# A change to a kernel

A Trainium2 kernel in raw Bass. Each change is traced through the code before it is run; then its result is given, and at the end why.

## The inputs

From the reference program:

~~~python
kernel_name = 'mk_sandwich_d1_jaxref_r4_39c34b'
_drawn_inputs = setup_inputs
def setup_inputs(seed: int=0):
    np.random.seed(seed)
    _w = jnp.asarray
    def _L0_attn_setup():
        import jax, jax.numpy as jnp
        import numpy as np
        B, S, D = (1, 1024, 256)
        H, KVH = (16, 4)
        DH = D // H
        GROUPS = H // KVH
        SCALE = DH ** (-0.5)
        key = jax.random.key(seed)
        ks = jax.random.split(key, 5)
        std = D ** (-0.5)
        return {'x': jax.random.normal(ks[0], (B, S, D), dtype=jnp.float32), 'Wq': jax.random.normal(ks[1], (D, D), dtype=jnp.float32) * std, 'Wk': jax.random.normal(ks[2], (KVH * DH, D), dtype=jnp.float32) * std, 'Wv': jax.random.normal(ks[3], (KVH * DH, D), dtype=jnp.float32) * std, 'Wo': jax.random.normal(ks[4], (D, D), dtype=jnp.float32) * std}
    _L0_attn_in = _L0_attn_setup()
    def _L0_ffn_setup():
        import jax, jax.numpy as jnp
        import numpy as np
        R = 64
        key = jax.random.key(seed)
        k1, k2, k3 = jax.random.split(key, 3)
        B, S, D_IN, D_OUT = (8, 1024, 256, 256)
        x = jax.random.normal(k1, (B, S, D_IN), dtype=jnp.float32)
        weight = jax.random.normal(k2, (D_OUT, D_IN), dtype=jnp.float32) * (1.0 / np.sqrt(D_IN))
        disha = jax.random.normal(k3, (R, D_OUT), dtype=jnp.float32) * 0.01
        return {'x': x, 'weight': weight, 'disha': disha}
    _L0_ffn_in = _L0_ffn_setup()
    _d = {'L0_attn_x': _L0_attn_in['x'], 'L0_attn_Wq': _L0_attn_in['Wq'], 'L0_attn_Wk': _L0_attn_in['Wk'], 'L0_attn_Wv': _L0_attn_in['Wv'], 'L0_attn_Wo': _L0_attn_in['Wo'], 'L0_ffn_weight': _L0_ffn_in['weight'], 'L0_ffn_disha': _L0_ffn_in['disha']}
    _x0 = _d['L0_attn_x']
    _d['L0_attn_x'] = jax.random.normal(jax.random.fold_in(jax.random.key(seed), 1), (16, 512, 256), dtype=_x0.dtype)
    del _x0
    return _d
def setup_inputs(seed=0):
    import zlib
    import numpy as np
    out = dict(_drawn_inputs(seed))
    spreads = {}
    factors = {}
    for name, (base, spread) in spreads.items():
        noise = np.random.default_rng([zlib.crc32(name.encode()), seed]).standard_normal(out[name].shape)
        drawn = base * np.exp(spread * noise) if base else spread * noise
        out[name] = jnp.asarray(drawn.astype(out[name].dtype))
    for name, factor in factors.items():
        out[name] = (out[name] * factor).astype(out[name].dtype)
    return out
~~~

## The kernel

This version passes the check below. Parts that the changes do not touch are left out, as marked.

~~~python
import concourse.bass as bass
from concourse import mybir
from contextlib import ExitStack
def sandwich_kernel(nc, x, wq, wk, wv, wo, wf, disha, out):
    F32, BF16 = mybir.dt.float32, mybir.dt.bfloat16
    ALU = mybir.AluOpType
    ACT = mybir.ActivationFunctionType
    AX = mybir.AxisListType
    B, S, D = x.shape
    H, DH, P = 16, 16, 128
    KVH = wk.shape[0] // DH
    HG = H // KVH
    R = disha.shape[0]
    NT = S // P
    NC = D // P
# ... lines 16 to 22 left out
    KM = KR + 3
    ST = 10
    P1 = 11
    P1S = 3
# ... lines 27 to 29 left out
    with ctx:
        def sb(name, shape, dt=F32):
            return ctx.enter_context(nc.sbuf_tensor(name, shape, dt))
        def sem(name):
            return ctx.enter_context(nc.semaphore(name))
# ... lines 35 to 44 left out
        identf = sb("identf", [P, P])
        identb = sb("identb", [P, P], BF16)
        causal = sb("causal", [P, P], BF16)
        powexp = sb("powexp", [P, NT])
        x_ln = sb("x_ln", [P, NT, D])
        xhat = sb("xhat", [P, NT, D])
        xT = sb("xT", [P, NC, S])
# ... lines 52 to 64 stand in the diff
        zc = sb("zc", [P, 64])
        rc = sb("rc", [P, 64])
        r_dram = nc.dram_tensor("r_scratch", (HG, KVH * S), F32, kind="Internal").ap()
        rrep = sb("rrep", [P, NC, S])
        oraw = sb("oraw", [P, NC, S])
# ... lines 70 to 72 left out
        x2hat = sb("x2hat", [P, NT, D])
        x2T = sb("x2T", [P, NC, S])
# ... lines 75 to 88 left out
        ln1, ln2, ln3, ln4 = Norm(1), Norm(2), Norm(3), Norm(4)
        bias4 = sb("bias4", [P, NT])
        ps_st = [ctx.enter_context(nc.psum_tensor(f"ps_st{i}", [P, S], F32)) for i in range(2)]
        ps_p1 = [ctx.enter_context(nc.psum_tensor(f"ps_p1{i}", [P, S], F32)) for i in range(P1S)]
        ps_pv = ctx.enter_context(nc.psum_tensor("ps_pv", [P, S], F32))
        ps_w = [ctx.enter_context(nc.psum_tensor(f"ps_w{i}", [P, S], F32)) for i in range(2)]
        w_loaded = sem("w_loaded")
        const_zeroed = sem("const_zeroed")
        const_ready = sem("const_ready")
        wo_permuted = sem("wo_permuted")
        w_transposed = sem("w_transposed")
        w_ready = sem("w_ready")
        x_ln_loaded = sem("x_ln_loaded")
        x_res_loaded = sem("x_res_loaded")
        xhat_ready = sem("xhat_ready")
        xT_in_psum = sem("xT_in_psum")
# ... lines 105 to 111 stand in the diff
        k_stacked = sem("k_stacked")
        q_stacked = sem("q_stacked")
        v_in_psum = sem("v_in_psum")
        v_ready = sem("v_ready")
# ... lines 116 to 120 left out
        m_split = sem("m_split")
        mT_in_psum = sem("mT_in_psum")
        mT_ready = sem("mT_ready")
# ... lines 124 to 128 left out
        oT_evacuated = sem("oT_evacuated")
# ... lines 130 to 136 left out
        tsum_ready = sem("tsum_ready")
        x2hat_ready = sem("x2hat_ready")
        x2T_in_psum = sem("x2T_in_psum")
        x2T_ready = sem("x2T_ready")
        f_in_psum = sem("f_in_psum")
        osum_ready = sem("osum_ready")
# ... lines 143 to 151 left out
            for b in range(end, B):
                step(b, b % 2, b + 1 < B, True)
# ... lines 154 to 165 stand in the diff
            sp.dma_start(x_ln[:], x_v[0]).then_inc(x_ln_loaded, 16)
            sp.dma_start(wq_sb[:], wq.rearrange("(c p) i -> p c i", p=P)).then_inc(w_loaded, 16)
            sp.dma_start(wkv_sb[0:64, :], wk).then_inc(w_loaded, 16)
            sp.dma_start(wkv_sb[64:128, :], wv).then_inc(w_loaded, 16)
            sp.dma_start(wo_sb[:], wo.rearrange("(c p) i -> p c i", p=P)).then_inc(w_loaded, 16)
            sp.dma_start(wf_sb[:], wf.rearrange("(c p) i -> p c i", p=P)).then_inc(w_loaded, 16)
            sp.dma_start(dish2[0:R, :], disha).then_inc(w_loaded, 16)
            sp.dma_start(dish2[R:2 * R, :], disha).then_inc(w_loaded, 16)
            def stack_k(d, par):
                sp.wait_ge(lo_ready, 3 * d + 1)
                for n, part in enumerate(K_PART):
                    sp.dma_start(KS[DH * n:DH * (n + 1), par, :, :],
                                 k_split[:, part, :]).then_inc(k_stacked, 16)
# ... lines 179 to 183 left out
            def stack_m(n, g, par):
                sp.wait_ge(mT_ready, n + 1)
                sp.dma_start(QS[KR:KM, par, HG * g:HG * (g + 1), :].rearrange("p h (t q) -> p (h t) q", q=P),
                             mT_sb[:, g % 2, :]).then_inc(m_stacked, 16)
            def gather_o(d, par):
                sp.wait_ge(oT_evacuated, 4 * d + 4)
                sp.dma_start(zc[:], OT[DH:P:2 * DH, par, :, :].rearrange("p g t -> p (g t)")).then_inc(z_gathered, 16)
                for c in range(HG):
                    sp.dma_start(oraw[64 * (c % 2):64 * (c % 2) + 64, c // 2, :],
                                 OT[32 * c:32 * c + DH, par, :, :]).then_inc(o_gathered, 16)
            def row_r(d):
                sp.wait_ge(recip_done, d + 1)
                sp.dma_start(r_dram.rearrange("c (k e) -> (c k) e", e=64), rc[:]).then_inc(r_rowed, 16)
            def spread_r(d):
                sp.wait_ge(r_rowed, 16 * (d + 1))
                for c in range(HG):
                    sp.dma_start(rrep[64 * (c % 2):64 * (c % 2) + 64, c // 2, :],
                                 r_dram[c].unsqueeze(0).broadcast_to([DH, KVH * S])).then_inc(r_spread, 16)
            def store_out(d, h):
# ... lines 203 to 209 stand in the diff
                sp.dma_start(x_ln[:], x_v[d]).then_inc(x_ln_loaded, 16)
            load_x_ln(1)
            stack_k(0, 0)
            stack_q(0, 0)
            stack_m(0, 0, 0)
# ... lines 215 to 229 stand in the diff
                if nxt:
                    stack_m(4 * b + 4, 0, 1 - par)
                if prev:
# ... lines 233 to 241 left out
            sp.wait_ge(out_stored[0], 16 * B)
            sp.wait_ge(out_stored[1], 16 * B)
# ... lines 244 to 250 stand in the diff
                        nc.tensor.transpose(ps_p1[0][:, D * c + P * o:D * c + P * (o + 1)],
                                            wq_sb[:, o, P * c:P * (c + 1)], identf[:])
                for c in range(NC):
                    nc.tensor.transpose(ps_p1[1][:, P * c:P * (c + 1)],
                                        wkv_sb[:, P * c:P * (c + 1)], identf[:]).then_inc(w_transposed, 1)
# ... lines 256 to 260 left out
                for c in range(NC):
                    for o in range(2):
                        last = nc.tensor.transpose(ps_w[1][:, D * c + P * o:D * c + P * (o + 1)],
                                                   wf_sb[:, o, P * c:P * (c + 1)], identf[:])
                last.then_inc(w_transposed, 1)
            def transpose_x(d, c):
                pe.wait_ge(xhat_ready, d + 1)
                for t in range(NT):
                    last = nc.tensor.transpose(ps_w[c][:, P * t:P * (t + 1)], xhat[:, t, P * c:P * (c + 1)], identf[:])
                last.then_inc(xT_in_psum, 1)
            def project(bank, weights):
                for c in range(NC):
                    last = nc.tensor.matmul(ps_w[bank][:], weights(c), xT[:, c, :], start=(c == 0), stop=(c == NC - 1))
                last.then_inc(qkv_in_psum, 1)
            def project_kv(d):
                pe.wait_ge(xT_ready, 2 * d + 2)
                project(0, lambda c: wkvT[:, c, :])
# ... lines 278 to 294 stand in the diff
                per = P1 * KVH
                if tile == 0:
# ... lines 297 to 299 left out
                if at >= P1S:
                    pe.wait_ge(p1_reduced, per * d + at - P1S + 1)
                elif not (isinstance(d, int) and d == 0):
                    before = max(i for i in range(per) if i % P1S == at)
                    pe.wait_ge(p1_reduced, per * d + before + 1 - per)
                ps = ps_p1[at % P1S]
                if tile < 8:
                    qt, h = 3 - tile // HG, tile % HG
                    heads, n = [h], P * (qt + 1)
                elif tile < 10:
# ... lines 310 to 312 left out
                for i, h in enumerate(heads):
                    nc.tensor.matmul(ps[:, n * i:n * (i + 1)], QS[0:KR, par, HG * g + h, P * qt:P * (qt + 1)],
                                     KS[0:KR, par, g, 0:n], start=(i == 0), stop=False, skip_group_check=True)
                k = len(heads)
# ... lines 317 to 332 stand in the diff
                    pe.wait_ge(m_stacked, 16 * (4 * b + g + 1))
                if not (isinstance(b, int) and b == 0 and at < 2):
                    pe.wait_ge(exp_done, ST * KVH * b + at - 1)
                ps = ps_st[t % 2]
                if t < HG:
                    last = nc.tensor.matmul(ps[:], KS[0:KM, par, g, 0:P], QS[0:KM, par, HG * g + t, :],
                                            start=True, stop=True)
                elif t < 2 * HG:
# ... lines 341 to 343 left out
                    last = nc.tensor.matmul(ps[:, 0:P], KS[0:KM, par, g, 3 * P:S], QS[0:KM, par, h, 3 * P:S],
                                            start=True, stop=True)
                else:
                    h = HG * g + 2 * (t - 2 * HG)
# ... lines 348 to 358 stand in the diff
                    lo = {0: 0, 1: P, 3: 0, 2: 2 * P * (h % 2)}[kt]
                    width = S - P * kt
                    last = nc.tensor.matmul(ps_pv[32 * h:32 * (h + 1), P * kt:S], V1[:, par, kt, g, :],
                                            PT[:, slot, lo:lo + width], start=(kt == 0), stop=(kt == 2),
                                            tile_position=(0, 32 * h), skip_group_check=True)
                if kt == 2:
                    last.then_inc(pv_done, 1)
            def out_project(d, h):
                if h == 0:
                    pe.wait_ge(o_normed, 2 * d + 2)
                for t in range(2):
                    for c in range(NC):
                        last = nc.tensor.matmul(ps_w[h][:, D * t:D * (t + 1)],
# ... lines 372 to 385 stand in the diff
                                                x2T[:, c, P * (2 * h + t):P * (2 * h + t + 1)], wfT[:, c, :],
                                                start=(c == 0), stop=(c == NC - 1), skip_group_check=True)
                last.then_inc(f_in_psum, 1)
            transpose_weights()
            pe.wait_ge(w_ready, 4)
            for c in range(NC):
                transpose_x(0, c)
            project_kv(0)
            project_q0(0)
            project_q1(0)
# ... lines 396 to 404 stand in the diff
                for g in range(KVH):
                    n = n0 + g
                    for t in range(ST):
                        st_tile(b, g, t, par)
                        for ahead, pg, tile in p1_at(g, t):
                            if ahead == 0 or nxt:
                                p1_tile(b + ahead, pg, tile, par if ahead == 0 else 1 - par)
                        if not (first and g == 0):
                            if t == 1:
                                pv(n - 1, (g - 1) % KVH, par if g else 1 - par, 1)
# ... lines 415 to 470 stand in the diff
                pv(KVH * B - 1, last_g, last_par, kt)
# ... lines 472 to 481 stand in the diff
                act.wait_ge(xT_in_psum, 2 * d + c + 1)
                nc.scalar.copy(xT[:, c, :], ps_w[c][:]).then_inc(xT_ready, 1)
            def split_hi_k(d):
# ... lines 485 to 492 stand in the diff
                    act.wait_ge(q_stacked, 16 * len(Q_PART) * d)
                nc.scalar.mul(q_split[:, HI, half, :], ps_w[1 - half][:], SCALE).then_inc(hi_ready, 1)
# ... lines 495 to 506 stand in the diff
                    act.wait_ge(pv_done, 4 * b + g - 1)
                nc.scalar.activation(PT[:, ST * (g % 2) + t, :], ps_st[t % 2][:], ACT.Exp).then_inc(exp_done, 1)
            def copy_oT(n, g, par, d):
                act.wait_ge(pv_done, n + 1)
                if g == 0 and not (isinstance(d, int) and d < 2):
                    act.wait_ge(z_gathered, 16 * (d - 1))
                    act.wait_ge(o_gathered, 64 * (d - 1))
                nc.scalar.copy(OT[:, par, g, :], ps_pv[:]).then_inc(oT_evacuated, 1)
            def apply_ln3(d, h):
                act.wait_ge(ln3.shift_done, 2 * d + h + 1)
                for t in (2 * h, 2 * h + 1):
# ... lines 518 to 526 stand in the diff
                    act.wait_ge(out_stored[h], 16 * d)
                for t in (2 * h, 2 * h + 1):
                    last = nc.scalar.activation(outb[:, t, :], osum[:, t, :], ACT.Identity, bias=bias4[:, t:t + 1])
                last.then_inc(out_ready, 1)
            act.wait_ge(w_ready, 4)
# ... lines 532 to 538 left out
            def step(b, par, nxt, prev):
                n0 = 4 * b
                first = isinstance(b, int) and b == 0
                for g in range(KVH):
                    for t in range(ST):
# ... lines 544 to 574 stand in the diff
            over_batches(act, step)
            copy_oT(KVH * B - 1, KVH - 1, (B - 1) % 2, B - 1)
            apply_ln3(B - 1, 0)
            apply_ln3(B - 1, 1)
            copy_x2T(B - 1, 0)
            copy_x2T(B - 1, 1)
            finish_out(B - 1, 0)
            finish_out(B - 1, 1)
# ... lines 583 to 588 stand in the diff
            def permute_wo():
                dve.wait_ge(w_loaded, 16 * 7)
                for o in range(2):
                    for cc in range(NC):
                        src = wo_sb[:, o, :].rearrange("p (g c d) -> p c d g", g=KVH, c=HG)[:, 2 * cc:2 * cc + 2, :, :]
                        dst = wo_perm[:, o, P * cc:P * (cc + 1)].rearrange("p (c d g) -> p c d g", c=2, d=DH)
                        last = nc.vector.tensor_copy(dst, src)
                last.then_inc(wo_permuted, 1)
            def lay_out_weights():
# ... lines 598 to 603 left out
                for c in range(NC):
                    nc.vector.tensor_copy(wkvT[:, c, 0:64].rearrange("p (d g) -> p d g", d=DH),
                                          ps_p1[1][:, P * c:P * c + 64].rearrange("p (g d) -> p d g", g=KVH))
                    last = nc.vector.tensor_copy(wkvT[:, c, 64:P], ps_p1[1][:, P * c + 64:P * (c + 1)])
# ... lines 608 to 612 left out
            def stats(ln, src, tiles, done):
                for t in tiles:
                    last = nc.vector.bn_stats(ln.stats[:, t, :], src(t))
                last.then_inc(ln.stats_done, 1)
            def aggregate(ln, tiles, done):
# ... lines 618 to 620 left out
                for t in tiles:
                    last = nc.vector.bn_aggr(ln.mv[:, t, :], ln.stats[:, t, :])
# ... lines 623 to 628 left out
            def ln1_stats(d):
                dve.wait_ge(x_ln_loaded, 16 * (d + 1))
                stats(ln1, lambda t: x_ln[:, t, :], range(NT), d)
                aggregate(ln1, range(NT), d)
            def ln1_apply(d):
                dve.wait_ge(ln1.rstd_done, d + 1)
                if not (isinstance(d, int) and d == 0):
                    dve.wait_ge(xT_in_psum, 2 * d)
                for t in range(NT):
                    last = nc.vector.tensor_scalar(xhat[:, t, :], x_ln[:, t, :], ln1.mv[:, t, 0:1],
                                                   ln1.rstd[:, t:t + 1], ALU.subtract, ALU.mult)
                last.then_inc(xhat_ready, 1)
# ... lines 641 to 647 stand in the diff
                if not (isinstance(d, int) and d == 0):
                    dve.wait_ge(lo_ready, 3 * d + i - 2)
                nc.vector.scalar_tensor_tensor(resid[0:rows, i, :], ps[0:rows, :], scale, part(HI),
                                               ALU.mult, ALU.subtract).then_inc(resid_ready, 1)
                dve.wait_ge(resid_ready, 3 * d + i + 1)
                nc.vector.tensor_copy(part(MID), resid[0:rows, i, :]).then_inc(mid_ready, 1)
            def p1_reduce(d, g, tile):
                at = P1 * g + tile
                n = 4 * d + g
                if tile == 0 and not (isinstance(d, int) and d == 0 and g < 2):
                    dve.wait_ge(m_split, n - 1)
                dve.wait_ge(p1_in_psum, P1 * n + tile + 1)
                ps = ps_p1[at % P1S]
# ... lines 661 to 679 left out
            def ln2_apply(d, h):
# ... lines 681 to 685 left out
                for t in (2 * h, 2 * h + 1):
                    last = nc.vector.scalar_tensor_tensor(tsum[:, t, :], ps_w[h][:, D * (t % 2):D * (t % 2 + 1)],
# ... lines 688 to 694 left out
            def ln4_stats(d, h):
                dve.wait_ge(f_in_psum, 2 * d + h + 1)
                stats(ln4, lambda t: ps_w[h][:, D * (t % 2):D * (t % 2 + 1)], (2 * h, 2 * h + 1), 2 * d + h)
                aggregate(ln4, (2 * h, 2 * h + 1), 2 * d + h)
            def ln4_apply(d, h):
# ... lines 700 to 703 left out
                for t in range(a, b):
                    last = nc.vector.scalar_tensor_tensor(osum[:, t, :], ps_w[h][:, D * (t % 2):D * (t % 2 + 1)],
                                                          ln4.rstd[:, t:t + 1], tsum[:, t, :], ALU.mult, ALU.add)
                last.then_inc(osum_ready, 1)
                shift(ln4, h, 2 * d + h)
                dve.wait_ge(ln4.shift_done, 2 * d + h + 1)
                dve.wait_ge(osum_ready, 2 * d + h + 3)
                nc.vector.tensor_tensor(bias4[:, a:b], ln4.shift[:, a:b], ln2.shift[:, a:b],
                                        ALU.add).then_inc(bias4_ready, 1)
            dve.sem_inc(osum_ready, 2)
            constants()
            permute_wo()
            ln1_stats(0)
            ln1_apply(0)
# ... lines 718 to 727 stand in the diff
                        for ahead, pg, tile in p1_at(g, t):
# ... lines 729 to 744 stand in the diff
                            if (g, t) == (1, 9):
                                ln2_stats(b - 1, 0)
# ... lines 747 to 753 left out
                                ln3_stats(b - 1, 1)
                            if (g, t) == (2, 4):
# ... lines 756 to 768 stand in the diff
            for h in range(2):
# ... lines 770 to 780 left out
        def _(pool):
            def constants():
                nc.gpsimd.memset(identf[:], 0.0).then_inc(const_zeroed, 1)
                nc.gpsimd.memset(identb[:], 0.0).then_inc(const_zeroed, 1)
                nc.gpsimd.memset(causal[:], 0.0).then_inc(const_zeroed, 1)
                pool.wait_ge(const_zeroed, 3)
                for m in (identf, identb):
                    nc.gpsimd.affine_select(out=m[:], in_=m[:], compare_op=ALU.not_equal, fill=1.0, base=0,
                                            pattern=[[-1, P]], channel_multiplier=1).then_inc(const_ready, 1)
                nc.gpsimd.affine_select(out=causal[:], in_=causal[:], compare_op=ALU.is_ge, fill=NEG, base=0,
                                        pattern=[[-1, P]], channel_multiplier=1).then_inc(const_ready, 1)
# ... lines 792 to 798 stand in the diff
                pool.wait_ge(ln.eps_done, done + 1)
                nc.gpsimd.tensor_tensor(ln.rstd[:, a:b], ln.veps[:, a:b], powexp[:, a:b],
                                        ALU.pow).then_inc(ln.rstd_done, 1)
            def split_lo(d, i):
                pool.wait_ge(mid_ready, 3 * d + i + 1)
                rows = 64 if i == 0 else P
                part = (lambda p: k_split[:, p, :]) if i == 0 else (lambda p: q_split[:, p, i - 1, :])
# ... lines 806 to 812 stand in the diff
                m = mneg[:, g % 2, :]
                nc.gpsimd.tensor_copy(msplit[:, HI, :], m).then_inc(m_hi, 1)
# ... lines 815 to 821 stand in the diff
                nc.gpsimd.tensor_tensor(msplit[:, LO, :], mres[:], msplit[:, MID, :], ALU.subtract).then_inc(m_split, 1)
            def mask(n, g, kind):
# ... lines 824 to 830 stand in the diff
                    v, blocks = v[:, :, 0:P], HG
# ... lines 832 to 838 left out
            def norm_o(d, par):
# ... lines 840 to 843 left out
                for c in range(NC):
                    nc.gpsimd.tensor_tensor(oT[:, c, :], oraw[:, c, :], rrep[:, c, :],
                                            ALU.mult).then_inc(o_normed, 1)
            constants()
# ... lines 848 to 882 stand in the diff
                rstd(ln2, (2 * h, 2 * h + 2), 2 * (B - 1) + h)
            for h in range(2):
                rstd(ln3, (2 * h, 2 * h + 2), 2 * (B - 1) + h)
# ... lines 886 to 888 left out
def kernel(**inputs):
# ... lines 890 to 894 left out
    for name in _INS:
        a = np.ascontiguousarray(inputs[name])
        arrays[name] = a
        args.append(nc.dram_tensor(name, a.shape, mybir.dt.from_np(a.dtype), kind="ExternalInput").ap())
# ... lines 899 to 902 left out
~~~

## The check

Each version is built for the chip and then run in the instruction-level simulator with its race detector on. The run must end, and the outputs must be finite and agree with the reference within bounds. A version can fail by a data race, a semaphore race, a deadlock, NaN or inf, wrong values, a read of memory that it has not written, or a refusal by the build. The simulator fills memory that was never written with NaN and refuses most reads of bytes that still belong to an earlier tile. The race detector takes semaphore waits and drains, with what follows from them, as order. Queue order serves between TensorE's matmuls and transposes, except in the row-tile case below; on another engine it does not order a compute instruction's write after an earlier compute instruction's read, whatever the distance. It also counts as data races, when nothing orders them, two engines on one PSUM bank and 32-partition quadrant, reads included; two matmuls from different row tiles of one tiling mode into one bank and quadrant; and two Pool instructions in which different Q7 cores both read or both write the same 16 partitions, the cores being counted from each operand's start partition. A wait on an engine's compute instruction covers its earlier compute instructions. Most reads of SBUF or PSUM bytes last written under another tensor's name are refused, padding included.

## Change 1, to the kernel above

~~~diff
--- before.py
+++ after.py
@@ -52,13 +52,13 @@
         q_split = sb("q_split", [P, 3, 2, S], BF16)
         k_split = sb("k_split", [64, 3, S], BF16)
         resid = sb("resid", [P, 3, S])
-        vT_sb = sb("vT_sb", [P, S])
+        kvT_sb = sb("kvT_sb", [P, S])
         QS = sb("QS", [P, 2, H, S], BF16)
         KS = sb("KS", [P, 2, KVH, S], BF16)
         V1 = sb("V1", [P, 2, NT, KVH, 2 * DH])
         mneg = sb("mneg", [P, 2, H])
         mres = sb("mres", [P, H])
-        msplit = sb("msplit", [P, 3, H], BF16)
+        msplit = sb("msplit", [P, P // H, H], BF16)
         mT_sb = sb("mT_sb", [3 * H, 2, P], BF16)
         PT = sb("PT", [P, 2 * ST, S])
         OT = sb("OT", [P, 2, KVH, S])
@@ -105,7 +105,7 @@
         xT_ready = sem("xT_ready")
         qkv_in_psum = sem("qkv_in_psum")
         hi_ready = sem("hi_ready")
-        vT_ready = sem("vT_ready")
+        kvT_ready = sem("kvT_ready")
         resid_ready = sem("resid_ready")
         mid_ready = sem("mid_ready")
         lo_ready = sem("lo_ready")
@@ -154,12 +154,14 @@
         def worked_out(eng, count):
             return count if isinstance(count, int) else eng.snap(eng.to_reg(count))
         def p1_at(g, t):
-            tiles = [(1, 7), (1, 8), (1, 9)] if t < 3 else [(2, t - 3)]
-            ahead, tile = tiles[t] if t < 3 else tiles[0]
-            found = [((g + ahead) // KVH, (g + ahead) % KVH, tile)]
-            if t == 2:
-                found.append(((g + ahead) // KVH, (g + ahead) % KVH, P1 - 1))
-            return found
+            tiles = [t] if t < ST - 1 else [t, P1 - 1]
+            return [((g + 2) // KVH, (g + 2) % KVH, tile) for tile in tiles]
+        PV0_AT = 7
+        Y_AT = [(1, 8), (1, 9)]
+        X2T_AT = [(2, 7), (2, 9)]
+        FFN_AT = [(3, 0), (3, 2)]
+        MT_AT = 4
+        mT_psum = ps_pv[:, 0:P // 2].bitcast(BF16)
         block = ctx.enter_context(nc.Block())
         @block.sync
         def _(sp):
@@ -203,7 +205,8 @@
                 sp.wait_ge(out_ready, 2 * d + h + 1)
                 sp.dma_start(out_v[d][:, 2 * h:2 * h + 2, :], outb[:, 2 * h:2 * h + 2, :]).then_inc(out_stored[h], 16)
             def load_x_res(d):
-                sp.wait_ge(tsum_ready, 2 * d)
+                if not (isinstance(d, int) and d == 0):
+                    sp.wait_ge(tsum_ready, 2 * d)
                 sp.dma_start(x_res[:], x_v[d]).then_inc(x_res_loaded, 16)
             def load_x_ln(d):
                 sp.wait_ge(xhat_ready, d)
@@ -215,15 +218,18 @@
             def step(b, par, nxt, prev):
                 if prev:
                     load_x_res(b - 1)
+                if not isinstance(b, int) or b + 2 < B:
+                    load_x_ln(b + 2)
+                if prev:
                     gather_o(b - 1, 1 - par)
+                stack_m(4 * b + 1, 1, par)
+                if prev:
                     row_r(b - 1)
-                stack_m(4 * b + 1, 1, par)
+                if nxt:
+                    stack_k(b + 1, 1 - par)
                 if prev:
                     spread_r(b - 1)
                 if nxt:
-                    stack_k(b + 1, 1 - par)
-                    if not isinstance(b, int) or b + 2 < B:
-                        load_x_ln(b + 2)
                     stack_q(b + 1, 1 - par)
                 stack_m(4 * b + 2, 2, par)
                 stack_m(4 * b + 3, 3, par)
@@ -244,7 +250,7 @@
         @block.tensor
         def _(pe):
             def transpose_weights():
-                pe.wait_ge(const_ready, 6)
+                pe.wait_ge(const_ready, 7)
                 pe.wait_ge(w_loaded, 16 * 7)
                 for c in range(NC):
                     for o in range(2):
@@ -278,17 +284,13 @@
             def project_q0(d):
                 project(1, lambda c: wqT[:, c, 0:P])
             def project_q1(d):
-                pe.wait_ge(resid_ready, 3 * d + 1)
-                pe.wait_ge(vT_ready, d + 1)
+                pe.wait_ge(hi_ready, 3 * d + 1)
                 project(0, lambda c: wqT[:, c, P:2 * P])
             def transpose_v(d):
-                v_by, q_by = worked_out(pe, d + 1), worked_out(pe, 3 * d + 2)
-                pe.wait_ge(w_ready, 4)
-                pe.wait_ge(vT_ready, v_by)
-                pe.wait_ge(resid_ready, q_by)
+                pe.wait_ge(kvT_ready, d + 1)
+                pe.wait_ge(resid_ready, 3 * d + 2)
                 for t in range(NT):
-                    last = nc.tensor.transpose(ps_w[1][:, 64 * t:64 * (t + 1)], vT_sb[64:P, P * t:P * (t + 1)],
-                                               identf[64:P, 64:P])
+                    last = nc.tensor.transpose(ps_w[1][:, P * t:P * (t + 1)], kvT_sb[:, P * t:P * (t + 1)], identf[:])
                 last.then_inc(v_in_psum, 1)
             def p1_tile(d, g, tile, par):
                 at = P1 * g + tile
@@ -317,16 +319,11 @@
                 diag = ps[:, 0:n * k].rearrange("p (h k) -> p h k", h=k)[:, :, n - P:n]
                 nc.tensor.matmul(diag, identb[:], causal[:].unsqueeze(1).broadcast_to([P, k, P]), start=False,
                                  stop=True, skip_group_check=True).then_inc(p1_in_psum, 1)
-            def transpose_m(n, g, bank_left=None):
-                split_by = worked_out(pe, n + 1)
-                if bank_left:
-                    left_by = worked_out(pe, bank_left[1])
-                pe.wait_ge(w_ready, 4)
-                pe.wait_ge(m_split, split_by)
-                if bank_left:
-                    pe.wait_ge(bank_left[0], left_by)
-                nc.tensor.transpose(ps_w[1][0:3 * H, 0:P // 2].bitcast(BF16), msplit[:].rearrange("p a b -> p (a b)"),
-                                    identb[:]).then_inc(mT_in_psum, 1)
+            def transpose_m(n):
+                pe.wait_ge(m_split, n + 1)
+                if not (isinstance(n, int) and n < 2):
+                    pe.wait_ge(oT_evacuated, n - 1)
+                nc.tensor.transpose(mT_psum, msplit[:].rearrange("p a b -> p (a b)"), identb[:]).then_inc(mT_in_psum, 1)
             def st_tile(b, g, t, par):
                 at = ST * g + t
                 if t == 0:
@@ -348,11 +345,15 @@
                     last = nc.tensor.matmul(ps[:].rearrange("p (h q) -> p h q", h=2), KS[0:KM, par, g, 2 * P:3 * P],
                                             QS[0:KM, par, h:h + 2, 2 * P:S], start=True, stop=True)
                 last.then_inc(st_in_psum, 1)
-            def pv(n, g, par, kt):
+            def pv(n, g, par, kt, v_count=None, bank_held=False):
                 tile = {0: 0, 1: HG, 3: HG, 2: 2 * HG}[kt]
                 pe.wait_ge(masked, 3 * n + {0: 1, 1: 2, 3: 2, 2: 3}[kt])
                 if kt == 0:
-                    if not (isinstance(n, int) and n == 0):
+                    if g == 0:
+                        pe.wait_ge(v_ready, v_count)
+                    if bank_held:
+                        pe.wait_ge(mT_ready, n + 2)
+                    else:
                         pe.wait_ge(oT_evacuated, n)
                 for h in range(HG):
                     slot = ST * (g % 2) + tile + (h // 2 if kt == 2 else h)
@@ -372,14 +373,15 @@
                                                 oT[:, c, P * (2 * h + t):P * (2 * h + t + 1)], woT[:, c, :],
                                                 start=(c == 0), stop=(c == NC - 1), skip_group_check=True)
                 last.then_inc(y_in_psum, 1)
-            def transpose_x2(d, c):
-                pe.wait_ge(x2hat_ready, 2 * d + 2)
-                for t in range(NT):
-                    last = nc.tensor.transpose(ps_w[c][:, P * t:P * (t + 1)], x2hat[:, t, P * c:P * (c + 1)], identf[:])
+            def transpose_x2(d, h):
+                pe.wait_ge(x2hat_ready, 2 * d + h + 1)
+                for c in range(NC):
+                    for t in range(2):
+                        last = nc.tensor.transpose(ps_w[h][:, D * c + P * t:D * c + P * (t + 1)],
+                                                   x2hat[:, 2 * h + t, P * c:P * (c + 1)], identf[:])
                 last.then_inc(x2T_in_psum, 1)
             def ffn(d, h):
-                if h == 0:
-                    pe.wait_ge(x2T_ready, 2 * d + 2)
+                pe.wait_ge(x2T_ready, 2 * d + h + 1)
                 for t in range(2):
                     for c in range(NC):
                         last = nc.tensor.matmul(ps_w[h][:, D * t:D * (t + 1)],
@@ -396,9 +398,10 @@
             transpose_v(0)
             for tile in range(P1):
                 p1_tile(0, 0, tile, 0)
-            transpose_m(0, 0, (v_ready, 1))
-            for tile in range(7):
+            for tile in range(P1):
                 p1_tile(0, 1, tile, 0)
+                if tile == MT_AT:
+                    transpose_m(0)
             def step(b, par, nxt, prev):
                 n0 = 4 * b
                 first = isinstance(b, int) and b == 0
@@ -415,56 +418,47 @@
                                 pv(n - 1, (g - 1) % KVH, par if g else 1 - par, 3)
                             if t == 2:
                                 pv(n - 1, (g - 1) % KVH, par if g else 1 - par, 2)
-                        if t == 6 and (g < 3 or nxt):
-                            bank_left = None
-                            if g == 0 and prev:
-                                bank_left = osum_ready, 2 * b
-                            if g == 1 and nxt:
-                                bank_left = v_ready, b + 2
-                            if g == 2 and prev:
-                                bank_left = tsum_ready, 2 * b
-                            if g == 3 and prev:
-                                bank_left = x2T_ready, 2 * b
-                            transpose_m(n + 1, (g + 1) % KVH, bank_left)
-                        if t == 7:
-                            pv(n, g, par, 0)
+                        if t == MT_AT and (g < 3 or nxt):
+                            transpose_m(n + 1)
+                        if t == PV0_AT:
+                            pv(n, g, par, 0, b + 1, g < 3 or nxt)
                         if nxt:
-                            if (g, t) == (0, 5):
+                            if (g, t) == (0, 0):
                                 if prev:
                                     pe.wait_ge(osum_ready, 2 * b - 1)
                                 transpose_x(b + 1, 0)
-                            if (g, t) == (0, 7):
-                                pe.wait_ge(mT_ready, n0 + 2)
+                            if (g, t) == (0, 1):
+                                if prev:
+                                    pe.wait_ge(osum_ready, 2 * b)
+                                else:
+                                    pe.wait_ge(v_ready, 1)
                                 transpose_x(b + 1, 1)
+                            if (g, t) == (0, 3):
+                                project_kv(b + 1)
+                            if (g, t) == (0, 4):
+                                project_q0(b + 1)
+                            if (g, t) == (0, 6):
+                                project_q1(b + 1)
                             if (g, t) == (0, 8):
-                                project_kv(b + 1)
-                            if (g, t) == (0, 9):
-                                project_q0(b + 1)
-                            if (g, t) == (1, 1):
-                                project_q1(b + 1)
-                            if (g, t) == (1, 4):
                                 transpose_v(b + 1)
                         if prev:
-                            if (g, t) == (1, 8):
+                            if (g, t) == Y_AT[0]:
                                 if nxt:
                                     pe.wait_ge(resid_ready, 3 * (b + 1) + 3)
                                 else:
                                     pe.wait_ge(osum_ready, 2 * b - 1)
                                 out_project(b - 1, 0)
-                            if (g, t) == (1, 9):
-                                pe.wait_ge(mT_ready, n0 + 3)
+                            if (g, t) == Y_AT[1]:
+                                if nxt:
+                                    pe.wait_ge(v_ready, b + 2)
+                                else:
+                                    pe.wait_ge(osum_ready, 2 * b)
                                 out_project(b - 1, 1)
-                            if (g, t) == (2, 8):
-                                transpose_x2(b - 1, 0)
-                            if (g, t) == (2, 9):
-                                pe.wait_ge(mT_ready, n0 + 4)
-                                transpose_x2(b - 1, 1)
-                            if (g, t) == (3, 3):
-                                ffn(b - 1, 0)
-                            if (g, t) == (3, 7):
-                                if nxt:
-                                    pe.wait_ge(mT_ready, n0 + 5)
-                                ffn(b - 1, 1)
+                            for h in range(2):
+                                if (g, t) == X2T_AT[h]:
+                                    transpose_x2(b - 1, h)
+                                if (g, t) == FFN_AT[h]:
+                                    ffn(b - 1, h)
             over_batches(pe, step)
             last_g, last_par = KVH - 1, (B - 1) % 2
             for kt in (1, 3, 2):
@@ -472,10 +466,10 @@
             pe.wait_ge(osum_ready, 2 * (B - 1) + 2)
             out_project(B - 1, 0)
             out_project(B - 1, 1)
-            transpose_x2(B - 1, 0)
-            transpose_x2(B - 1, 1)
-            ffn(B - 1, 0)
-            ffn(B - 1, 1)
+            for h in range(2):
+                transpose_x2(B - 1, h)
+            for h in range(2):
+                ffn(B - 1, h)
         @block.scalar
         def _(act):
             def copy_xT(d, c):
@@ -485,8 +479,8 @@
                 act.wait_ge(qkv_in_psum, 3 * d + 1)
                 if not (isinstance(d, int) and d == 0):
                     act.wait_ge(k_stacked, 16 * len(K_PART) * d)
+                nc.scalar.copy(kvT_sb[:], ps_w[0][:]).then_inc(kvT_ready, 1)
                 nc.scalar.copy(k_split[:, HI, :], ps_w[0][0:64, :]).then_inc(hi_ready, 1)
-                nc.scalar.copy(vT_sb[64:P, :], ps_w[0][64:P, :]).then_inc(vT_ready, 1)
             def split_hi_q(d, half):
                 act.wait_ge(qkv_in_psum, 3 * d + 2 + half)
                 if not (isinstance(d, int) and d == 0):
@@ -495,12 +489,13 @@
             def copy_v(d, par):
                 act.wait_ge(v_in_psum, d + 1)
                 nc.scalar.copy(V1[:, par, :, :, 0:DH],
-                               ps_w[1][:, 0:D].rearrange("p (t g d) -> p t g d", t=NT, d=DH)).then_inc(v_ready, 1)
+                               ps_w[1][:].rearrange("p (t k g d) -> p t k g d", t=NT, k=2, d=DH)[:, :, 1]
+                               ).then_inc(v_ready, 1)
             def copy_mT(n, g):
                 act.wait_ge(mT_in_psum, n + 1)
                 if not (isinstance(n, int) and n < 2):
                     act.wait_ge(m_stacked, 16 * (n - 1))
-                nc.scalar.copy(mT_sb[:, g % 2, :], ps_w[1][0:3 * H, 0:P // 2].bitcast(BF16)).then_inc(mT_ready, 1)
+                nc.scalar.copy(mT_sb[:, g % 2, :], mT_psum[0:3 * H, :]).then_inc(mT_ready, 1)
             def exp_tile(b, g, t):
                 act.wait_ge(st_in_psum, ST * (KVH * b + g) + t + 1)
                 if t == 0 and not (isinstance(b, int) and b == 0 and g < 2):
@@ -518,9 +513,10 @@
                     last = nc.scalar.activation(x2hat[:, t, :], tsum[:, t, :], ACT.Identity,
                                                 bias=ln3.shift[:, t:t + 1], scale=ln3.rstd[:, t:t + 1])
                 last.then_inc(x2hat_ready, 1)
-            def copy_x2T(d, c):
-                act.wait_ge(x2T_in_psum, 2 * d + c + 1)
-                nc.scalar.copy(x2T[:, c, :], ps_w[c][:]).then_inc(x2T_ready, 1)
+            def copy_x2T(d, h):
+                act.wait_ge(x2T_in_psum, 2 * d + h + 1)
+                nc.scalar.copy(x2T[:, :, 2 * P * h:2 * P * (h + 1)],
+                               ps_w[h][:].rearrange("p (c q) -> p c q", c=NC)).then_inc(x2T_ready, 1)
             def finish_out(d, h):
                 act.wait_ge(bias4_ready, 2 * d + h + 1)
                 if not (isinstance(d, int) and d == 0):
@@ -544,31 +540,31 @@
                         exp_tile(b, g, t)
                         if t == 3 and not (first and g == 0):
                             copy_oT(n0 + g - 1, (g - 1) % KVH, par if g else 1 - par, b if g else b - 1)
-                        if t == 7 and (g < 3 or nxt):
+                        if t == MT_AT + 1 and (g < 3 or nxt):
                             copy_mT(n0 + g + 1, (g + 1) % KVH)
                         if nxt:
-                            if (g, t) == (0, 6):
+                            if (g, t) == (0, 1):
                                 copy_xT(b + 1, 0)
+                            if (g, t) == (0, 2):
+                                copy_xT(b + 1, 1)
+                            if (g, t) == (0, 4):
+                                split_hi_k(b + 1)
+                            if (g, t) == (0, 5):
+                                split_hi_q(b + 1, 0)
                             if (g, t) == (0, 7):
-                                copy_xT(b + 1, 1)
+                                split_hi_q(b + 1, 1)
                             if (g, t) == (0, 9):
-                                split_hi_k(b + 1)
-                            if (g, t) == (1, 0):
-                                split_hi_q(b + 1, 0)
-                            if (g, t) == (1, 2):
-                                split_hi_q(b + 1, 1)
-                            if (g, t) == (1, 5):
                                 copy_v(b + 1, 1 - par)
                         if prev:
                             if (g, t) == (2, 5):
                                 apply_ln3(b - 1, 0)
                             if (g, t) == (2, 7):
                                 apply_ln3(b - 1, 1)
-                            if (g, t) == (2, 9):
+                            if (g, t) == (2, 8):
                                 copy_x2T(b - 1, 0)
                             if (g, t) == (3, 0):
                                 copy_x2T(b - 1, 1)
-                            if (g, t) == (3, 8):
+                            if (g, t) == (3, 7):
                                 finish_out(b - 1, 0)
                             if (g, t) == (3, 9):
                                 finish_out(b - 1, 1)
@@ -583,6 +579,7 @@
         @block.vector
         def _(dve):
             def constants():
+                nc.vector.memset(msplit[:], 0.0).then_inc(const_ready, 1)
                 nc.vector.memset(powexp[:], -0.5).then_inc(const_ready, 1)
                 nc.vector.memset(KS[KR:KM], 1.0).then_inc(const_ready, 1)
                 nc.vector.memset(V1[:, :, :, :, DH:2 * DH], 1.0).then_inc(const_ready, 1)
@@ -641,7 +638,8 @@
             def split_rest(d, i):
                 dve.wait_ge(hi_ready, 3 * d + i + 1)
                 if i == 0:
-                    rows, ps, scale, part = 64, ps_w[0], 1.0, lambda p: k_split[:, p, :]
+                    rows, ps, scale, part = 64, kvT_sb, 1.0, lambda p: k_split[:, p, :]
+                    dve.wait_ge(kvT_ready, d + 1)
                 else:
                     rows, ps, scale = P, ps_w[2 - i], SCALE
                     part = lambda p: q_split[:, p, i - 1, :]
@@ -718,10 +716,12 @@
             lay_out_weights()
             for i in range(3):
                 split_rest(0, i)
+            ln1_stats(1)
             for tile in range(P1):
                 p1_reduce(0, 0, tile)
-            for tile in range(7):
+            for tile in range(P1):
                 p1_reduce(0, 1, tile)
+            ln1_apply(1)
             def step(b, par, nxt, prev):
                 for g in range(KVH):
                     for t in range(ST):
@@ -729,16 +729,17 @@
                             if ahead == 0 or nxt:
                                 p1_reduce(b + ahead, pg, tile)
                         if nxt:
-                            if (g, t) == (0, 0):
-                                ln1_stats(b + 1)
-                            if (g, t) == (0, 3):
-                                ln1_apply(b + 1)
-                            if (g, t) == (1, 0):
+                            if (g, t) == (0, 5):
                                 split_rest(b + 1, 0)
-                            if (g, t) == (1, 1):
+                            if (g, t) == (0, 6):
                                 split_rest(b + 1, 1)
-                            if (g, t) == (1, 3):
+                            if (g, t) == (0, 8):
                                 split_rest(b + 1, 2)
+                            if not isinstance(b, int) or b + 2 < B:
+                                if (g, t) == (3, 1):
+                                    ln1_stats(b + 2)
+                                if (g, t) == (3, 7):
+                                    ln1_apply(b + 2)
                         if prev:
                             if (g, t) == (0, 7):
                                 recip(b - 1)
@@ -756,13 +757,13 @@
                                 shift(ln3, 0, 2 * (b - 1))
                             if (g, t) == (2, 6):
                                 shift(ln3, 1, 2 * (b - 1) + 1)
+                            if (g, t) == (3, 2):
+                                ln4_stats(b - 1, 0)
                             if (g, t) == (3, 4):
-                                ln4_stats(b - 1, 0)
-                            if (g, t) == (3, 6):
+                                ln4_stats(b - 1, 1)
+                            if (g, t) == (3, 5):
                                 ln4_apply(b - 1, 0)
                             if (g, t) == (3, 8):
-                                ln4_stats(b - 1, 1)
-                            if (g, t) == (3, 9):
                                 ln4_apply(b - 1, 1)
             over_batches(dve, step)
             recip(B - 1)
@@ -792,7 +793,7 @@
             def rstd(ln, tiles, done):
                 a, b = tiles
                 done_by = worked_out(pool, done + 1)
-                pool.wait_ge(const_ready, 6)
+                pool.wait_ge(const_ready, 7)
                 pool.wait_ge(ln.var_done, done_by)
                 nc.gpsimd.tensor_scalar(ln.veps[:, a:b], ln.mv[:, a:b, 1], EPS, None,
                                         ALU.add).then_inc(ln.eps_done, 1)
@@ -806,7 +807,7 @@
                 nc.gpsimd.tensor_tensor(part(LO), resid[0:rows, i, :], part(MID), ALU.subtract).then_inc(lo_ready, 1)
             def split_max(n, g):
                 maxima_by, parts_by = worked_out(pool, P1 * (n + 1)), worked_out(pool, n)
-                pool.wait_ge(const_ready, 6)
+                pool.wait_ge(const_ready, 7)
                 pool.wait_ge(p1_reduced, maxima_by)
                 if not (isinstance(n, int) and n == 0):
                     pool.wait_ge(mT_in_psum, parts_by)
@@ -815,7 +816,7 @@
                 pool.wait_ge(m_hi, n + 1)
                 nc.gpsimd.tensor_tensor(mres[:], m, msplit[:, HI, :], ALU.subtract).then_inc(m_res, 1)
                 done_by = worked_out(pool, n + 1)
-                pool.wait_ge(const_ready, 6)
+                pool.wait_ge(const_ready, 7)
                 pool.wait_ge(m_res, done_by)
                 nc.gpsimd.tensor_copy(msplit[:, MID, :], mres[:]).then_inc(m_mid, 1)
                 pool.wait_ge(m_mid, n + 1)
@@ -824,7 +825,7 @@
                 s0 = ST * (g % 2)
                 first, count = [(0, HG), (HG, HG), (2 * HG, 2)][kind]
                 done_by = worked_out(pool, ST * n + first + count)
-                pool.wait_ge(const_ready, 6)
+                pool.wait_ge(const_ready, 7)
                 pool.wait_ge(exp_done, done_by)
                 v = PT[:, s0 + first:s0 + first + count, :]
                 if kind == 0:
@@ -848,35 +849,36 @@
             rstd(ln1, (0, NT), 0)
             for i in range(3):
                 split_lo(0, i)
+            rstd(ln1, (0, NT), 1)
             split_max(0, 0)
             def step(b, par, nxt, prev):
                 n0 = 4 * b
                 for g in range(KVH):
                     n = n0 + g
-                    if g == 0 and nxt:
-                        rstd(ln1, (0, NT), b + 1)
-                    if g == 1 and nxt:
-                        split_lo(b + 1, 0)
-                        split_lo(b + 1, 1)
                     if g == 2 and prev:
                         rstd(ln2, (0, 2), 2 * (b - 1))
                         rstd(ln2, (2, 4), 2 * (b - 1) + 1)
                         rstd(ln3, (0, 2), 2 * (b - 1))
                     if g < 3 or nxt:
                         split_max(n + 1, (g + 1) % KVH)
+                    if g == 3 and (not isinstance(b, int) or b + 2 < B):
+                        rstd(ln1, (0, NT), b + 2)
+                    if g == 3 and prev:
+                        rstd(ln4, (0, 2), 2 * (b - 1))
                     mask(n, g, 0)
-                    if g == 1 and nxt:
-                        split_lo(b + 1, 2)
+                    if g == 0 and nxt:
+                        split_lo(b + 1, 0)
+                        split_lo(b + 1, 1)
                     if g == 2 and prev:
                         rstd(ln3, (2, 4), 2 * (b - 1) + 1)
                     if g == 3 and prev:
-                        rstd(ln4, (0, 2), 2 * (b - 1))
+                        rstd(ln4, (2, 4), 2 * (b - 1) + 1)
                     if g == 1 and prev:
                         norm_o(b - 1, 1 - par)
                     mask(n, g, 1)
+                    if g == 0 and nxt:
+                        split_lo(b + 1, 2)
                     mask(n, g, 2)
-                    if g == 3 and prev:
-                        rstd(ln4, (2, 4), 2 * (b - 1) + 1)
             over_batches(pool, step)
             norm_o(B - 1, (B - 1) % 2)
             for h in range(2):
~~~

### Trace

1. Hunks in diff order.
- `vT_sb` becomes `kvT_sb` [P,S]; `msplit` becomes [P,8,H] bf16; the semaphore is renamed `kvT_ready`.
- `p1_at` now gives all tiles of group g+2; placement constants are added; `mT_psum` is bf16 columns 0:128 over `ps_pv`.
- SP: the `load_x_res` wait becomes conditional; `load_x_ln(b+2)`, `stack_m`, `row_r` and `stack_k` are reordered.
- PE: `const_ready` 7; `project_q1` waits on `hi_ready`; `transpose_v` takes full tiles; `transpose_m` moves to `ps_pv`; `pv`, `transpose_x2`, `ffn` and the placements change.
- ACT: whole kv copy, new `copy_v` view, `copy_mT`, `copy_x2T` by half, placements.
- DVE: `msplit` memset, `split_rest` reads `kvT_sb`, LN1 runs one batch earlier, LN4 is reordered.
- Pool: `const_ready` 7, LN1 rstd earlier, `split_lo` and LN4 rstd moved.

2. `const_ready`: DVE gives 4 (msplit, powexp, KS, V1) and Pool 3 (two identities, causal), total 7. Every printed wait is 7. Pool's first `msplit` write follows 7, so it is ordered after the memset, and parts 3..7 hold zeros before PE reads all 128 columns. Growth is 160 bytes per partition.

3. `transpose_m` shape: in [128,8·16=128] bf16, identity 128×128 bf16, out `ps_pv[:,0:64].bitcast(BF16)` = [128,128]. Output row a·16+h gives rows 0..47 for the three parts, which `mT_psum[0:48]` reads. Rows are even in length, as the Trainium skill's PSUM page requires of a 2-byte transpose.

4. Does the shared `ps_pv` bank lose partial sums? The same page says such a transpose clears the bank's bits. In group g: `pv(n-1)` kt 1,3,2 ends at t=2, ACT `copy_oT(n-1)` at t=3 gives `oT_evacuated` n, `transpose_m(n+1)` at t=4 waits for n, `copy_mT` at t=5 gives `mT_ready` n+2, and `pv(n,kt=0)` at t=7 waits for n+2 with start=True. No sum is open at t=4.
First trip: `transpose_m(1)` has no evacuation wait. Does it overwrite the bank under `copy_mT(0)`? The earlier `m_stacked` wait of 16 follows `stack_m(0)`, which follows `mT_ready` 1, so it does not. Last group: no transpose, and `pv(63)` waits `oT_evacuated` 63.

5. `msplit`/`mneg` reuse: `split_max(n+1)` waits `mT_in_psum` n+1. P1 of group n+2 starts at t=0, and `p1_reduce` waits `m_split` n+1, produced by `split_max(n)` one group earlier. `split_max(n+1)` needs 11(n+2) reductions, all done one group before. In the prelude, 22 tiles cover groups 0 and 1. No cycle.

6. kv path. ACT writes `kvT_sb`, then k_split HI and `hi_ready`. DVE reads `kvT_sb` after `kvT_ready` d+1. `project_q1` overwrites `ps_w[0]` after `hi_ready` 3d+1, which covers both ACT reads; DVE no longer reads that bank for K. Who protects the next write of `kvT_sb`? `qkv_in_psum` 3d+1 comes from PE after `transpose_v(d-1)`, and `k_stacked` 48d follows lo, mid and resid of the DVE read. Ordered.
`transpose_v` writes 4·128=512 columns; V lies at 128t+64. The view (t k g d) with k=1 picks t·128+64+16g+d, matching the earlier V order. It overwrites q0's bank after `resid_ready` 3d+2.

7. V1: `copy_v(b+1)` at (0,9) writes the half last read by batch b-1 in pv at (0,1..2). Its `v_in_psum` wait follows those PE matmuls. `pv` at g=0 waits `v_ready` b+1 before the first read.

8. `ps_w` at step start. b=0: bank 0 was last read by `split_rest(0,2)`. The waits of `p1_tile` at tile 0 are left out; the printed `m_stacked` wait sits after `stack_q(0,0)` in SP order. It follows `m_split` 1, which Pool issues after `split_lo(0,2)`, hence after the resid read. Bank 1 waits `v_ready` 1. b=1: `osum_ready` 1 and 2 are met by the initial increment of 2; the readers of batch 1's projections are covered through later `m_split`/`m_stacked` and `exp_done`. b=8: `osum_ready` 15 and 16 are exactly `ln4_apply(6,0)` and `(6,1)`: 2+12+1 and 2+12+2.
Out projection: `resid_ready` 3(b+1)+3 frees bank 0, `v_ready` b+2 frees bank 1. In the last step osum 29 and 30 do.

9. x2: half h fills `ps_w[h]` columns 256c+128t; `copy_x2T` puts (c,q) at x2T[:,c,256h+q]; `ffn` reads 128(2h+t). Same layout. `x2hat_ready` 2d+h+1 follows tsum from that half's bank, and `x2T_ready` 2d+h+1 precedes ffn into the same bank. DVE LN4 reads follow `f_in_psum`.

10. LN1 early. Prelude: SP loads x(1) after `xhat_ready` 1, DVE takes stats(1), Pool rstd(1) precedes `split_max(0)`, DVE applies after `xT_in_psum` 2. Step 0 loads x(2) after `xhat_ready` 2. Stats(2) at (3,1) wait 48, apply(2) at (3,7) waits `xT_in_psum` 4, given in step 0. Middle b: load b+2 waits `xhat_ready` b+2, from the preceding step. In step 14 the guard drops load, stats, apply and rstd alike; it is the guard SP already used for this load.

11. Deadlock in group 0: `transpose_x` at t=0,1; ACT copies at 1,2; kv at 3; ACT split 4; DVE 5; q0 at 4; ACT 5; DVE 6; q1 at 6; ACT 7; DVE 8; v at 8; ACT 9. Pool runs mask kind 0, lo 0 and 1, mask 1, lo 2, mask 2; pv kt 0 at t=7 needs only kind 0. SP: gather after ACT t=3, `stack_m` after t=5, `row_r` after DVE 7, `stack_k` after lo 0, spread, `stack_q`. All forward.

12. Deadlock in group 3: Pool waits on DVE (3,1) and (3,2) before mask 0. Those need SP's early load and ffn at PE (3,0), fed by ACT (2,8). PE up to (3,2) needs only masks of group 2. LN4 rstd h=1 waits on DVE (3,4), fed by ffn(1) at (3,2) and ACT (3,0). The applies at (3,5) and (3,8) follow. LN4 halves use disjoint tiles. Whether `aggregate` holds a further wait is left out.

13. `load_x_res(0)` without its wait: the removed value was 0, and nothing used `x_res` before.

14. Forecast: no fault was found. The riskiest new access is the bf16 transpose into `ps_pv` between two pv groups, closed by `oT_evacuated` before it and by `pe.wait_ge(mT_ready, n + 2)` after it. What remains open is the left-out LN waits. The version is expected to pass.

Verdict before the run: it passes the check (chance of passing: 85 in 100).

### Result

The version passed the check.

## Why change 1 passed

A near version failed with a data race:

~~~text
PsumBankConflict: PSUM bank conflict (core 0): DVE READ(ps_w0) and the earlier Activation READ(ps_w0) both use PSUM bank 6, partitions 0-31, and nothing orders them: the earlier instruction is Activation instruction #4 and engine DVE is only synchronized with Activation instructions through #3.
Prior Instruction I-3474 : ACT TensorCopy out=[dt.float32@kvT_sb_set:[[512, 128], [1, 512]]] in=[dt.float32@ps_w0_set:[[512, 128], [1, 512]]]  update:S[kvT_ready]++1
[cut]
~~~

From that version to this one (the hunks that bear on the fault; 9 others are left out):

~~~diff
--- before.py
+++ after.py
@@ -286,8 +285,8 @@
                 project(1, lambda c: wqT[:, c, 0:P])
             def project_q1(d):
-                pe.wait_ge(resid_ready, 3 * d + 1)
-                pe.wait_ge(kvT_ready, d + 1)
+                pe.wait_ge(hi_ready, 3 * d + 1)
                 project(0, lambda c: wqT[:, c, P:2 * P])
             def transpose_v(d):
+                pe.wait_ge(kvT_ready, d + 1)
                 pe.wait_ge(resid_ready, 3 * d + 2)
                 for t in range(NT):
@@ -479,6 +480,6 @@
                 if not (isinstance(d, int) and d == 0):
                     act.wait_ge(k_stacked, 16 * len(K_PART) * d)
+                nc.scalar.copy(kvT_sb[:], ps_w[0][:]).then_inc(kvT_ready, 1)
                 nc.scalar.copy(k_split[:, HI, :], ps_w[0][0:64, :]).then_inc(hi_ready, 1)
-                nc.scalar.copy(kvT_sb[:], ps_w[0][:]).then_inc(kvT_ready, 1)
             def split_hi_q(d, half):
                 act.wait_ge(qkv_in_psum, 3 * d + 2 + half)
@@ -638,5 +639,6 @@
                 dve.wait_ge(hi_ready, 3 * d + i + 1)
                 if i == 0:
-                    rows, ps, scale, part = 64, ps_w[0], 1.0, lambda p: k_split[:, p, :]
+                    rows, ps, scale, part = 64, kvT_sb, 1.0, lambda p: k_split[:, p, :]
+                    dve.wait_ge(kvT_ready, d + 1)
                 else:
                     rows, ps, scale = P, ps_w[2 - i], SCALE
~~~

The place most easily broken is the K/V bank `ps_w[0]` after `project_kv`. ScalarE copies it twice, and VectorE needs the same K values.

In the near version VectorE read `ps_w[0]` after `hi_ready`, while the full-height `kvT_sb` copy came behind the `hi_ready` increment. The message says this: Activation instruction #4 is the `kvT_sb` copy, and DVE is "only synchronized with Activation instructions through #3". Both accesses are reads. The check's bank rule counts reads, and the Trainium skill's PSUM page says a ScalarE read with a VectorE read on one bank and quadrant raises the collision.

This version takes VectorE off the bank: `rows, ps, scale, part = 64, kvT_sb, 1.0` behind `dve.wait_ge(kvT_ready, d + 1)`. The copy also moves ahead of the `k_split` copy. So `pe.wait_ge(hi_ready, 3 * d + 1)` in `project_q1` covers both ScalarE reads before the bank is rewritten, and `transpose_v` waits on `kvT_ready`.

The kernel before the change also placed its V copy after `hi_ready`. That copy read only `ps_w[0][64:P, :]`, while VectorE read rows 0 to 63: different quadrants. Widening the copy to all 128 partitions removed that protection.

The moved `mT_psum` in `ps_pv` is held by `oT_evacuated` before the transpose and `mT_ready` before the next `pv`.

On a chip. No chip run of this version is shown, and a pass in the simulator leaves that open.

The trace in hindsight. The forecast was right. Step 6 decided it: it states that `hi_ready` 3d+1 covers both ScalarE reads and that "DVE no longer reads that bank for K", which is the near version's conflict removed. Step 14 calls the `ps_pv` transpose the riskiest access; its waits do close it, but the run shown broke on `ps_w[0]`.

Step 6's "`k_stacked` 48d" is a guess: the code gives `16 * len(K_PART) * d`, and `K_PART` is left out; the order argued does not depend on the number.

Steps 8 and 12 met left-out lines, the `p1_tile` tile 0 waits and the body of `aggregate`. The pass settles the doubt over the hidden LN waits for this check.

To carry over. When a PSUM copy is widened to more partitions, check again which 32-partition quadrants it now shares with another engine's read. Check too that the semaphore this reader waits on is incremented at or after that copy.
